# A change to a kernel

A Trainium2 kernel in Tile. Each change is traced through the code before it is run; then its result is given, and at the end why.

## The inputs

From the reference program:

~~~python
kernel_name = 'mk_seq_postln_d1_jaxref_r4_c9e7ab'
_drawn_inputs = setup_inputs
def setup_inputs(seed: int=0):
    np.random.seed(seed)
    _w = jnp.asarray
    def _L0_attn_setup():
        import jax, jax.numpy as jnp
        import numpy as np
        B, T, D_MODEL, D_STATE = (8, 512, 256, 64)
        key = jax.random.key(seed)
        ks = jax.random.split(key, 11)
        def lecun(k, shape):
            fan_in = shape[0]
            return jax.random.normal(k, shape, jnp.float32) / jnp.sqrt(jnp.float32(fan_in))
        return {'x': jax.random.normal(ks[0], (B, T, D_MODEL), jnp.float32), 'W_in': lecun(ks[1], (D_MODEL, D_STATE)), 'b_in': jnp.zeros((D_STATE,), jnp.float32), 'W_gate': lecun(ks[2], (D_MODEL, D_MODEL)), 'b_gate': jnp.zeros((D_MODEL,), jnp.float32), 'A': lecun(ks[3], (D_STATE, D_STATE)), 'Bm': lecun(ks[4], (D_STATE, D_STATE)), 'C': lecun(ks[5], (D_MODEL, D_STATE)), 'D': lecun(ks[6], (D_MODEL, D_STATE)), 'W_out': lecun(ks[7], (D_MODEL, D_MODEL)), 'b_out': jnp.zeros((D_MODEL,), jnp.float32)}
    _L0_attn_in = _L0_attn_setup()
    def _L0_ffn_setup():
        import jax, jax.numpy as jnp
        import numpy as np
        def _binarize(w):
            alpha = jax.lax.stop_gradient(jnp.mean(jnp.abs(w), axis=1, keepdims=True))
            bw = alpha * jnp.sign(w)
            return w + jax.lax.stop_gradient(bw - w)
        key = jax.random.key(seed)
        k1, k2, k3, k4, k5 = jax.random.split(key, 5)
        D, H = (256, 1024)
        x = jax.random.normal(k1, (64, 196, D), dtype=jnp.float32)
        w1 = jax.random.normal(k2, (H, D), dtype=jnp.float32) * 0.02
        b1 = jax.random.normal(k3, (H,), dtype=jnp.float32) * 0.02
        w2 = jax.random.normal(k4, (D, H), dtype=jnp.float32) * 0.02
        b2 = jax.random.normal(k5, (D,), dtype=jnp.float32) * 0.02
        return {'x': x, 'w1': w1, 'b1': b1, 'w2': w2, 'b2': b2}
    _L0_ffn_in = _L0_ffn_setup()
    _d = {'L0_attn_x': _L0_attn_in['x'], 'L0_attn_W_in': _L0_attn_in['W_in'], 'L0_attn_b_in': _L0_attn_in['b_in'], 'L0_attn_W_gate': _L0_attn_in['W_gate'], 'L0_attn_b_gate': _L0_attn_in['b_gate'], 'L0_attn_A': _L0_attn_in['A'], 'L0_attn_Bm': _L0_attn_in['Bm'], 'L0_attn_C': _L0_attn_in['C'], 'L0_attn_D': _L0_attn_in['D'], 'L0_attn_W_out': _L0_attn_in['W_out'], 'L0_attn_b_out': _L0_attn_in['b_out'], 'L0_ffn_w1': _L0_ffn_in['w1'], 'L0_ffn_b1': _L0_ffn_in['b1'], 'L0_ffn_w2': _L0_ffn_in['w2'], 'L0_ffn_b2': _L0_ffn_in['b2']}
    _x0 = _d['L0_attn_x']
    _d['L0_attn_x'] = jax.random.normal(jax.random.fold_in(jax.random.key(seed), 1), (2, 4096, 256), dtype=_x0.dtype)
    del _x0
    return _d
def setup_inputs(seed=0):
    import zlib
    import numpy as np
    out = dict(_drawn_inputs(seed))
    spreads = {'L0_attn_b_in': (0.0, 0.52), 'L0_attn_b_gate': (0.0, 0.727), 'L0_attn_b_out': (0.0, 0.1)}
    factors = {'L0_ffn_b1': 8.0, 'L0_ffn_b2': 2.923}
    for name, (base, spread) in spreads.items():
        noise = np.random.default_rng([zlib.crc32(name.encode()), seed]).standard_normal(out[name].shape)
        drawn = base * np.exp(spread * noise) if base else spread * noise
        out[name] = jnp.asarray(drawn.astype(out[name].dtype))
    for name, factor in factors.items():
        out[name] = (out[name] * factor).astype(out[name].dtype)
    return out
~~~

## The kernel

This version passes the check below.

~~~python
from contextlib import ExitStack
import concourse.bass as bass
import concourse.tile as tile
from concourse import mybir
from concourse._compat import with_exitstack
from concourse.masks import make_identity
FP = mybir.dt.float32
FR = mybir.dt.float32r
I32 = mybir.dt.int32
AF = mybir.ActivationFunctionType
ALU = mybir.AluOpType
AX = mybir.AxisListType
PSUM = bass.MemoryType.PSUM
P = 128
B, T, DM, S, H = 2, 4096, 256, 64, 1024
KD = DM // P
KH = H // P
SEG = 64
L = T // SEG
WARM = 48
N = 512
HN = N // 2
SPC = N // SEG
NC = L // SPC
TB = N // P
EPS = 1e-5
TOL = 2.0**-20
TGB = 9
XTB = 8
OB = 1
ROWS = (slice(0, S), slice(S, P))
@with_exitstack
def gated_recurrence_then_binary_ffn(
    ctx: ExitStack,
    tc: tile.TileContext,
    x: bass.AP,
    xT: bass.AP,
    W_in: bass.AP,
    b_in: bass.AP,
    W_gate: bass.AP,
    b_gate: bass.AP,
    AB: bass.AP,
    CD: bass.AP,
    W_out: bass.AP,
    b_out: bass.AP,
    w1: bass.AP,
    w1T: bass.AP,
    b1: bass.AP,
    w2T: bass.AP,
    b2: bass.AP,
    out: bass.AP,
):
    nc = tc.nc
    cp = ctx.enter_context(tc.tile_pool(name="const", bufs=1))
    xp = ctx.enter_context(tc.tile_pool(name="xin", bufs=2))
    wk = ctx.enter_context(tc.tile_pool(name="work", bufs=2))
    sm = ctx.enter_context(tc.tile_pool(name="small", bufs=4))
    p_s = ctx.enter_context(tc.tile_pool(name="p_s", bufs=1, space=PSUM))
    p_m = ctx.enter_context(tc.tile_pool(name="p_m", bufs=1, space=PSUM))
    p_1 = ctx.enter_context(tc.tile_pool(name="p_1", bufs=3, space=PSUM))
    p_2 = ctx.enter_context(tc.tile_pool(name="p_2", bufs=1, space=PSUM))
    st = [cp.tile([P, L + 1, SEG], FP, name=f"st{b}") for b in range(B)]
    h_of = [st[b][ROWS[b]] for b in range(B)]
    u_of = [st[b][ROWS[1 - b]] for b in range(B)]
    w_in = cp.tile([P, KD, S], FP, name="w_in")
    ab = cp.tile([P, B, S], FP, name="ab")
    cd = cp.tile([P, B, DM], FP, name="cd")
    w_gate = cp.tile([P, KD, DM], FP, name="w_gate")
    w_out = cp.tile([P, KD, DM], FP, name="w_out")
    sg1 = cp.tile([P, KD, H], FR, name="sg1")
    sg2 = cp.tile([P, KH, DM], FR, name="sg2")
    bin_c = cp.tile([P, 1], FP, name="bin_c")
    bg_c = cp.tile([P, KD], FP, name="bg_c")
    b1_c = cp.tile([P, KH], FP, name="b1_c")
    al1 = cp.tile([P, KH], FP, name="al1")
    al2 = wk.tile([P, 2, DM], FP, tag="y", name="al2", bufs=1)
    bo_r = cp.tile([P, DM], FP, name="bo_r")
    b2_r = cp.tile([P, DM], FP, name="b2_r")
    al2_r = cp.tile([P, DM], FP, name="al2_r")
    ident = cp.tile([P, P], FP, name="ident")
    ones = cp.tile([P, P], FP, name="ones")
    neg_half = cp.tile([P, TB], FP, name="neg_half")
    cnt = cp.tile([P, 2], FP, name="cnt")
    flag = cp.tile([1, 1], I32, name="flag")
    flag_f = cp.tile([1, 1], FP, name="flag_f")
    x_tiles = {}
    def load_xT(b, c):
        x_tiles[b, c] = xp.tile([P, KD, N], FP, tag="xt", name=f"xt{b}_{c}", bufs=XTB)
        nc.sync.dma_start(out=x_tiles[b, c], in_=xT[b, c])
    u_order = [(i + (L - WARM) // SPC) % NC for i in range(NC)]
    nc.scalar.dma_start(out=w_in, in_=W_in)
    for k in range(KD):
        for b in range(B):
            c = u_order[0]
            if k == 0:
                x_tiles[b, c] = xp.tile([P, KD, N], FP, tag="xt", name=f"xt{b}_{c}", bufs=XTB)
            nc.sync.dma_start(out=x_tiles[b, c][:, k, :], in_=xT[b, c][:, k, :])
    nc.scalar.dma_start(out=bin_c, in_=b_in)
    nc.scalar.dma_start(out=ab, in_=AB)
    nc.scalar.dma_start(out=bg_c, in_=b_gate)
    nc.scalar.dma_start(out=w_gate, in_=W_gate)
    for b in range(B):
        nc.gpsimd.memset(h_of[b][:, L - WARM, :], 0.0)
        nc.gpsimd.memset(h_of[b][:, 0, 0:1], 0.0)
    nc.gpsimd.memset(ones, 1.0)
    nc.gpsimd.memset(neg_half, -0.5)
    make_identity(nc, ident)
    nc.scalar.activation(flag_f, neg_half[0:1, 0:1], AF.Gelu)
    nc.vector.tensor_scalar(bg_c, bg_c, 0.5, None, ALU.mult)
    def u_chunk(c):
        ps = p_1.tile([P, N], FP, tag="h", name=f"ps_u{c}")
        for k in range(KD):
            for i in range(2):
                for b in range(B):
                    nc.tensor.matmul(
                        ps[ROWS[1 - b], bass.ts(i, HN)],
                        w_in[:, k, :],
                        x_tiles[b, c][:, k, bass.ts(i, HN)],
                        start=k == 0 and i == 0,
                        stop=k == KD - 1,
                        skip_group_check=True,
                    )
                if k == KD - 1 and i == 1:
                    for b in range(B):
                        r = ROWS[1 - b]
                        nc.vector.tensor_scalar(
                            u_of[b][:, bass.ts(c, SPC), :].rearrange("p j k -> p (j k)"),
                            ps[r, :],
                            bin_c[r, :],
                            None,
                            ALU.add,
                        )
                yield
    p_h = p_s.tile([P, SEG], FP, name="ps_s")
    def steps(j):
        for b in range(B):
            nc.tensor.matmul(
                p_h[ROWS[b], :], ab[:, b, :], st[b][:, j, :], start=True, stop=True
            )
        for b in range(B):
            nc.scalar.activation(h_of[b][:, j + 1, :], p_h[ROWS[b], :], AF.Tanh)
    def first_states():
        for b in range(B):
            nc.scalar.copy(h_of[b][:, 0, 1:SEG], h_of[b][:, L, 0 : SEG - 1])
    def compare():
        d = cp.tile([P, SEG - 1], FP, name="d")
        for b in range(B):
            r = ROWS[b]
            nc.vector.tensor_sub(d[r, :], h_of[b][:, L, 0 : SEG - 1], h_of[b][:, 0, 1:SEG])
        nc.vector.tensor_mul(d, d, d)
        nc.vector.tensor_scalar(d, d, TOL * TOL, None, ALU.is_le)
        nc.vector.tensor_reduce(cnt[:, 0:1], d, AX.X, ALU.add)
    def count():
        ps = p_1.tile([P, N], FP, tag="h", name="ps_cnt")
        nc.tensor.matmul(ps[0:1, 0:1], ones[:, 0:1], cnt[:, 0:1], start=True, stop=True)
        nc.vector.tensor_copy(flag, ps[0:1, 0:1])
    def load_weights():
        nc.sync.dma_start(out=cd, in_=CD)
        nc.sync.dma_start(out=w_out, in_=W_out)
        nc.sync.dma_start(out=bo_r, in_=b_out.partition_broadcast(P))
        nc.sync.dma_start(out=b2_r, in_=b2.partition_broadcast(P))
        nc.sync.dma_start(out=b1_c, in_=b1)
    def halve_weights():
        nc.vector.tensor_scalar(w_out, w_out, 0.5, None, ALU.mult)
        nc.vector.tensor_scalar(bo_r, bo_r, 0.5, None, ALU.mult)
    def signs(dst, src, nm):
        for i in range(2):
            neg = wk.tile([P, N], FP, tag="xlo", name=f"neg{nm}_{i}")
            nc.vector.tensor_scalar(neg, src[:, bass.ts(i, N)], 0.0, None, ALU.is_lt)
            nc.vector.scalar_tensor_tensor(
                dst[:, bass.ts(i, N)], src[:, bass.ts(i, N)], 0.0, neg, ALU.is_gt, ALU.subtract
            )
    w_tiles = {}
    def load_w(n):
        half = bass.ts(n % 2, KH // 2)
        if n < 2:
            t = wk.tile([P, H], FP, tag="h", name=f"w1t{n}")
            nc.sync.dma_start(out=t, in_=w1T[:, n, :])
            t2 = wk.tile([P, KH // 2, DM], FP, tag="xhi", name=f"w1n{n}")
            nc.sync.dma_start(out=t2, in_=w1[:, half, :])
            w_tiles[n] = t, t2
        else:
            t = wk.tile([P, KH // 2, DM], FP, tag="h", name=f"w2t{n}")
            nc.sync.dma_start(out=t, in_=w2T[:, half, :])
            w_tiles[n] = t, None
    def prepare_w(n):
        half = bass.ts(n % 2, KH // 2)
        t, t2 = w_tiles[n]
        if n < 2:
            nc.vector.tensor_reduce(al1[:, half], t2, AX.X, ALU.add, apply_absolute_value=True)
            nc.vector.tensor_scalar(al1[:, half], al1[:, half], 1.0 / DM, None, ALU.mult)
            signs(sg1[:, n, :], t, f"a{n}")
        else:
            nc.vector.tensor_reduce(
                al2[:, n % 2, :],
                t.rearrange("p j d -> p d j"),
                AX.X,
                ALU.add,
                apply_absolute_value=True,
            )
            signs(
                sg2[:, half, :].rearrange("p j d -> p (j d)"),
                t.rearrange("p j d -> p (j d)"),
                f"b{n}",
            )
    def mean_w2():
        ps = p_1.tile([P, N], FP, tag="h", name="ps_al2")
        for i in range(2):
            nc.tensor.matmul(ps[:, :DM], ones, al2[:, i, :], start=i == 0, stop=i == 1)
        nc.vector.tensor_scalar(al2_r, ps[:, :DM], 1.0 / H, None, ALU.mult)
        yield
    def stats(r, name, blocks=range(TB)):
        cut = slice(blocks[0], blocks[-1] + 1)
        bs = sm.tile([P, TB, 6], FP, tag="bs", name=f"bs_{name}")
        mv = sm.tile([P, TB, 2], FP, tag="mv", name=f"mv_{name}")
        rs = sm.tile([P, TB], FP, tag="rs", name=f"rs_{name}")
        for i in blocks:
            nc.vector.bn_stats(bs[:, i, :], r[:, i, :])
        for i in blocks:
            nc.vector.bn_aggr(mv[:, i, :], bs[:, i, :])
        nc.vector.tensor_scalar(rs[:, cut], mv[:, cut, 1], EPS, None, ALU.add)
        nc.gpsimd.tensor_tensor(rs[:, cut], rs[:, cut], neg_half[:, cut], ALU.pow)
        return mv, rs
    waiting = None
    def later(what, *args):
        if waiting is None:
            what(*args)
        else:
            waiting.append((what, args))
    class Chunk:
        def __init__(self, b, c, name, at=lambda a, b, c: a[b, c], x_tile=None):
            self.b, self.c, self.nm, self.at, self.xt = b, c, name, at, x_tile
        def load_x(self):
            self.xt = xp.tile([P, KD, N], FP, tag="xt", name=f"xt_{self.nm}", bufs=XTB)
            nc.sync.dma_start(out=self.xt, in_=self.at(xT, self.b, self.c))
        def load(self):
            b, c, nm = self.b, self.c, self.nm
            self.hu = xp.tile([P, N], FP, tag="hu", name=f"hu{nm}", bufs=3)
            for r, src in (
                (ROWS[b], h_of[b][:, bass.ds(c * SPC + 1, SPC), :]),
                (ROWS[1 - b], u_of[b][:, bass.ds(c * SPC, SPC), :]),
            ):
                nc.sync.dma_start(out=self.hu[r, :], in_=src.rearrange("p j k -> p (j k)"))
            self.xn = xp.tile([P, TB, DM], FP, tag="xn", name=f"xn{nm}", bufs=4)
            nc.sync.dma_start(out=self.xn, in_=self.at(x, b, c))
            nc.gpsimd.tensor_tensor(
                self.xn, self.xn, bo_r.unsqueeze(1).to_broadcast([P, TB, DM]), ALU.add
            )
        def gate(self):
            self.t = wk.tile([P, KD, N], FP, tag="tg", name=f"tg{self.nm}", bufs=TGB)
            for m in range(KD):
                ps = p_1.tile([P, N], FP, tag="h", name=f"ps_g{self.nm}_{m}")
                for k in range(KD):
                    for i in range(2):
                        nc.tensor.matmul(
                            ps[:, bass.ts(i, HN)],
                            w_gate[:, k, bass.ts(m, P)],
                            self.xt[:, k, bass.ts(i, HN)],
                            start=k == 0 and i == 0,
                            stop=k == KD - 1,
                            skip_group_check=True,
                        )
                        if k == KD - 1 and i == 1:
                            later(self.tanh, m, ps)
                        yield
        def tanh(self, m, ps):
            nc.scalar.activation(
                self.t[:, m, :], ps, AF.Tanh, bias=bg_c[:, m : m + 1], scale=0.5
            )
        def mix(self):
            nm, xt_ = self.nm, self.xt
            ps = p_m.tile([P, KD, N], FP, tag="m", name=f"ps_y{nm}")
            for m in range(KD):
                nc.tensor.matmul(
                    ps[:, m, :], cd[:, self.b, bass.ts(m, P)], self.hu, start=True, stop=True
                )
                if m < KD - 1:
                    yield
            d = wk.tile([P, KD, N], FP, tag="y", name=f"d{nm}", bufs=1)
            nc.vector.tensor_sub(d, ps, xt_)
            nc.vector.scalar_tensor_tensor(d, self.t, 1.0, d, ALU.add, ALU.mult)
            y = self.y = self.t
            nc.vector.scalar_tensor_tensor(y, xt_, 2.0, d, ALU.mult, ALU.add)
            yield
        def project(self, half, pool=p_m, tag="m"):
            nm = self.nm
            if half == 0:
                self.ps_z = pool.tile([P, TB, DM], FP, tag=tag, name=f"ps_z{nm}")
            last = (half + 1) * TB // 2 - 1
            for i in range(half * TB // 2, last + 1):
                for k in range(KD):
                    nc.tensor.matmul(
                        self.ps_z[:, i, :],
                        self.y[:, k, bass.ts(i, P)],
                        w_out[:, k, :],
                        start=k == 0,
                        stop=k == KD - 1,
                    )
                if i < last:
                    yield
            if half == 1:
                x1 = self.x1 = self.xn
                nc.vector.scalar_tensor_tensor(x1, self.xn, 2.0, self.ps_z, ALU.mult, ALU.add)
                self.st1 = stats(x1, f"a{nm}")
            yield
        def norm(self):
            mv, rs = self.st1
            nm = sm.tile([P, TB], FP, tag="nm", name=f"nm_{self.nm}")
            nc.vector.scalar_tensor_tensor(nm, mv[:, :, 0], -1.0, rs, ALU.mult, ALU.mult)
            for i in range(TB):
                r = self.x1[:, i, :]
                nc.scalar.activation(r, r, AF.Identity, bias=nm[:, i : i + 1], scale=rs[:, i : i + 1])
            yield
        def turn(self):
            nm = self.nm
            ps = p_m.tile([P, KD, N], FP, tag="m", name=f"ps_t{nm}")
            for k in range(KD):
                for i in range(TB):
                    nc.tensor.transpose(
                        ps[:, k, bass.ts(i, P)], self.x1[:, i, bass.ts(k, P)], ident
                    )
            self.hi = wk.tile([P, KD, N], FR, tag="xhi", name=f"xhi{nm}")
            self.lo = wk.tile([P, KD, N], FR, tag="xlo", name=f"xlo{nm}")
            nc.scalar.copy(self.hi, ps)
            nc.vector.tensor_sub(self.lo, ps, self.hi.bitcast(FP))
            nc.gpsimd.tensor_tensor(
                self.x1, self.x1, b2_r.unsqueeze(1).to_broadcast([P, TB, DM]), ALU.add
            )
            self.h = {}
            yield
        def up(self, g):
            nm = f"{self.nm}_{g}"
            h = wk.tile([P, 2, N], FP, tag="h", name=f"h{nm}")
            for i in range(2):
                j = 2 * g + i
                ps = p_1.tile([P, N], FP, tag="h", name=f"ps_h{nm}_{i}")
                for n, (k, part) in enumerate((k, p) for k in range(KD) for p in (self.hi, self.lo)):
                    nc.tensor.matmul(
                        ps,
                        sg1[:, k, bass.ts(j, P)],
                        part[:, k, :],
                        start=n == 0,
                        stop=n == 2 * KD - 1,
                    )
                nc.scalar.activation(
                    h[:, i, :],
                    ps,
                    AF.Gelu,
                    bias=b1_c[:, j : j + 1],
                    scale=al1[:, j : j + 1],
                )
                if i == 0:
                    yield
            hi = wk.tile([P, 2, N], FR, tag="hhi", name=f"hhi{nm}", bufs=3)
            nc.scalar.copy(hi, h)
            self.h[g] = h, hi
            yield
        def low(self, g):
            h, hi = self.h[g]
            lo = wk.tile([P, 2, N], FR, tag="hlo", name=f"hlo{self.nm}_{g}", bufs=3)
            nc.vector.tensor_sub(lo, h, hi.bitcast(FP))
            self.h[g] = hi, lo
            yield
        def down_part(self, j, tb):
            for part in self.h[j // 2]:
                nc.tensor.matmul(
                    self.ps_o[:, tb, :],
                    part[:, j % 2, bass.ts(tb, P)],
                    sg2[:, j, :],
                    start=j == 0 and part is self.h[j // 2][0] and tb % 2 == 0,
                    stop=j == KH - 1 and part is self.h[j // 2][1],
                    skip_group_check=True,
                )
        def scale(self, blocks=range(TB)):
            cut = slice(blocks[0], blocks[-1] + 1)
            self.o = wk.tile([P, TB, DM], FP, tag="o", name=f"o{self.nm}_{blocks[0]}", bufs=OB)
            row = al2_r.unsqueeze(1).to_broadcast([P, len(blocks), DM])
            nc.vector.tensor_tensor(self.o[:, cut, :], self.ps_o[:, cut, :], row, ALU.mult)
        def add(self, blocks=range(TB)):
            cut = slice(blocks[0], blocks[-1] + 1)
            nc.vector.tensor_add(self.x1[:, cut, :], self.x1[:, cut, :], self.o[:, cut, :])
            self.st2 = stats(self.x1, f"b{self.nm}_{blocks[0]}", blocks)
            yield
        def store(self, blocks=range(TB), of=None):
            cut = slice(blocks[0], blocks[-1] + 1)
            mv, rs = of or self.st2
            for i in blocks:
                r = self.x1[:, i, :]
                nc.vector.tensor_scalar(
                    r, r, mv[:, i, 0:1], rs[:, i : i + 1], ALU.subtract, ALU.mult
                )
            nc.sync.dma_start(
                out=self.at(out, self.b, self.c)[:, cut, :], in_=self.x1[:, cut, :]
            )
            yield
        def down(self, g):
            nm = self.nm
            if g == 0:
                self.ps_o = p_2.tile([P, TB, DM], FP, tag="o", name=f"ps_o{nm}")
            for i in range(2):
                for tb in range(TB):
                    self.down_part(2 * g + i, tb)
                if i == 0:
                    yield
            if g == KH // 2 - 1:
                self.scale()
            yield
        def down_end(self):
            for tb in range(TB):
                one = range(tb, tb + 1)
                for j in range(KH // 2, KH):
                    self.down_part(j, tb)
                self.scale(one)
                before = self.st2 if tb > 0 else None
                yield from self.add(one)
                if tb > 0:
                    yield from self.store(range(tb - 1, tb), before)
            yield from self.store(one)
        def redo(self):
            self.load_x()
            self.load()
            for what, n in (("gate", 0), ("mix", 0), ("project", 2), ("norm", 0), ("turn", 0)):
                for args in [(i,) for i in range(n)] or [()]:
                    for _ in getattr(self, what)(*args):
                        pass
            for g in range(KH // 2):
                for what in (self.up, self.low, self.down):
                    for _ in what(g):
                        pass
            for what in (self.add, self.store):
                for _ in what():
                    pass
    ch = [Chunk(b, c, f"{b}_{c}") for c in range(NC) for b in range(B)]
    COST = {"u": 430, "gate": 430, "mix": 860, "project": 860, "turn": 860, "up": 860, "down": 860}
    plan = [("warm", j) for j in range(L - WARM, L)] + [("main", j) for j in range(L)]
    done = 0
    since = 0
    have_u = set()
    def ready():
        return done < len(plan) and plan[done][1] // SPC in have_u
    def next_steps():
        nonlocal done
        kind, j = plan[done]
        if kind == "main" and j == 0:
            first_states()
        steps(j)
        done += 1
        if done == len(plan):
            compare()
        for what, args in waiting or ():
            what(*args)
        if waiting:
            waiting.clear()
    def emit(what, pieces, pace=2800):
        nonlocal since
        for _ in pieces:
            since += COST.get(what, 0)
            if since >= pace:
                since = min(since - pace, pace // 2)
                if ready():
                    next_steps()
    def do(i, what, *args, pace=2800):
        if not 0 <= i < len(ch):
            return
        if what == "load":
            need = WARM + (ch[i].c + 1) * SPC
            while done < need:
                next_steps()
            ch[i].load()
        elif what == "load_x":
            ch[i].load_x()
        else:
            emit(what, getattr(ch[i], what)(*args), pace)
    def do_u(c, pace):
        emit("u", u_chunk(c), pace)
        have_u.add(c)
    def do_gate(i, pace):
        ch[i].xt = ch[i].xt or x_tiles[ch[i].b, ch[i].c]
        emit("gate", ch[i].gate(), pace)
    def load_both(c):
        for b in range(B):
            load_xT(b, c)
    ET = mybir.EngineType
    with tc.manual_schedule(engines={ET.PE, ET.Activation, ET.DVE}):
        waiting = []
        load_both(3)
        do_u(2, 1 << 30)
        since = 0
        for n, (c, gates, load) in enumerate(
            [
                (3, (4,), (0,)),
                (4, (5,), (4, 5)),
                (5, (0,), (1,)),
                (6, (1,), (6,)),
                (7, (2,), (7,)),
                (0, (3,), ()),
                (1, (), ()),
            ]
        ):
            for m in load:
                load_both(m)
            if n == 1:
                load_weights()
            if 1 <= n < 5:
                load_w(n - 1)
            if n == 3:
                halve_weights()
            if 3 <= n < 7:
                prepare_w(n - 3)
            if n == 0:
                do_gate(gates[0], 583)
                do_u(c, 583)
            else:
                do_u(c, 583)
                for g in gates:
                    do_gate(g, 583)
        do(6, "load_x")
        do(7, "load_x")
        do(8, "load_x")
        do(0, "load")
        do(1, "load")
        do_gate(6, 583)
        emit("", mean_w2())
        do(0, "mix", pace=800)
        do_gate(7, 583)
        do(1, "mix", pace=800)
        do(0, "project", 0, pace=800)
        do(0, "project", 1, pace=800)
        do(1, "project", 0, p_2, "o", pace=800)
        do(1, "project", 1, pace=800)
        do_gate(8, 583)
        while waiting:
            next_steps()
        waiting = None
        do(0, "norm")
        do(2, "load")
        do(0, "turn", pace=800)
        for i in (4, 5):
            do(i, "load_x")
        for c in range(len(ch)):
            do(c + 6, "load_x")
            do(c, "up", 0)
            do(c, "low", 0)
            do(c - 1, "down", 2)
            do(c + 3, "load")
            do(c + 1, "norm")
            do(c + 2, "mix")
            do(c, "up", 1)
            do(c - 1, "down", 3)
            do(c + 1, "turn")
            do(c, "low", 1)
            do(c - 1, "add")
            if c >= 4:
                do(c + 5, "gate")
            do(c, "up", 2)
            do(c, "low", 2)
            do(c - 1, "store")
            do(c, "down", 0)
            do(c + 2, "project", 0)
            do(c, "up", 3)
            do(c, "down", 1)
            do(c, "low", 3)
            do(c + 2, "project", 1)
            if c == len(ch) - 4:
                count()
        do(len(ch) - 1, "down_end")
    hs = [cp.tile([P, L + 1], FP, name=f"hs{b}") for b in range(B)]
    met = nc.values_load(flag, min_val=0, max_val=B * S * (SEG - 1))
    with tc.If(met < B * S * (SEG - 1)):
        for b in range(B):
            nc.vector.memset(hs[b][ROWS[b], L : L + 1], 0.0)
        with tc.For_i(0, SEG, 1) as k:
            for b in range(B):
                nc.vector.tensor_copy(hs[b][ROWS[b], 0:1], hs[b][ROWS[b], L : L + 1])
                nc.vector.tensor_copy(
                    hs[b][ROWS[1 - b], 0:L].unsqueeze(2), u_of[b][:, 0:L, bass.ds(k, 1)]
                )
            for j in range(L):
                for b in range(B):
                    nc.tensor.matmul(
                        p_h[ROWS[b], 0:1], ab[:, b, :], hs[b][:, j : j + 1], start=True, stop=True
                    )
                for b in range(B):
                    nc.scalar.activation(hs[b][ROWS[b], j + 1 : j + 2], p_h[ROWS[b], 0:1], AF.Tanh)
            for b in range(B):
                nc.vector.tensor_copy(
                    h_of[b][:, 1 : L + 1, bass.ds(k, 1)], hs[b][ROWS[b], 1 : L + 1].unsqueeze(2)
                )
        for b in range(B):
            with tc.For_i(0, NC, 1) as c:
                again = Chunk(b, c, f"{b}_s", lambda a, b, c: a[b, bass.ds(c, 1)].squeeze(0))
                again.redo()
def kernel(**inputs):
    import numpy as np
    import concourse.bacc as bacc
    from concourse.bass_utils import run_bass_kernel_spmd
    v = {k.removeprefix("L0_"): np.asarray(a) for k, a in inputs.items()}
    rows = lambda a, n: np.ascontiguousarray(a.reshape(n, P, -1).transpose(1, 0, 2))
    both = lambda a, b: np.stack([np.concatenate([a, b], 0), np.concatenate([b, a], 0)], 1)
    xs = v["attn_x"].reshape(B, SEG, L, DM).transpose(0, 2, 1, 3).reshape(B, NC, N, DM)
    arrays = {
        "x": xs.reshape(B, NC, TB, P, DM).transpose(0, 1, 3, 2, 4),
        "xT": xs.reshape(B, NC, N, KD, P).transpose(0, 1, 4, 3, 2),
        "W_in": rows(v["attn_W_in"], KD),
        "b_in": np.concatenate([v["attn_b_in"]] * 2).reshape(P, 1),
        "W_gate": rows(v["attn_W_gate"], KD),
        "b_gate": v["attn_b_gate"].reshape(KD, P).T,
        "AB": both(v["attn_A"], v["attn_Bm"]),
        "CD": both(v["attn_C"].T, v["attn_D"].T),
        "W_out": rows(v["attn_W_out"], KD),
        "b_out": v["attn_b_out"],
        "w1": rows(v["ffn_w1"], KH),
        "w1T": rows(v["ffn_w1"].T, KD),
        "b1": v["ffn_b1"].reshape(KH, P).T,
        "w2T": rows(v["ffn_w2"].T, KH),
        "b2": v["ffn_b2"],
    }
    arrays = {f"in_{k}": np.ascontiguousarray(a) for k, a in arrays.items()}
    nc = bacc.Bacc("TRN2", target_bir_lowering=False, num_devices=1)
    args = [
        nc.dram_tensor(k, a.shape, mybir.dt.from_np(a.dtype), kind="ExternalInput").ap()
        for k, a in arrays.items()
    ]
    args.append(nc.dram_tensor("out_y", (B, NC, P, TB, DM), FP, kind="ExternalOutput").ap())
    with tile.TileContext(nc) as tc:
        gated_recurrence_then_binary_ffn(tc, *args)
    r = run_bass_kernel_spmd(nc, [arrays], core_ids=[0])
    y = r.results[0]["out_y"].transpose(0, 1, 3, 2, 4).reshape(B, L, SEG, DM)
    return np.ascontiguousarray(y.transpose(0, 2, 1, 3).reshape(B, T, DM))
~~~

## The check

Each version is built for the chip and then run in the instruction-level simulator with its race detector on. The run must end, and the outputs must be finite and agree with the reference within bounds. A version can fail by a data race, a semaphore race, a deadlock, NaN or inf, wrong values, a read of memory that it has not written, or a refusal by the build. The simulator fills memory that was never written with NaN and refuses most reads of bytes that still belong to an earlier tile. Tile gives a tile its slot at its first write; tiles of one tag take their slots in the order in which the code first writes them, while other ready work may be reordered; a deadlock over slots is found when the kernel is built.

## Change 1, to the kernel above

~~~diff
--- before.py
+++ after.py
@@ -227,6 +227,9 @@
             what(*args)
         else:
             waiting.append((what, args))
+            if len(waiting) > 1:
+                what, args = waiting.pop(0)
+                what(*args)
     class Chunk:
         def __init__(self, b, c, name, at=lambda a, b, c: a[b, c], x_tile=None):
             self.b, self.c, self.nm, self.at, self.xt = b, c, name, at, x_tile
@@ -447,6 +450,9 @@
         done += 1
         if done == len(plan):
             compare()
+        if done == WARM + SPC:
+            for b in range(B):
+                ch[b].load()
         for what, args in waiting or ():
             what(*args)
         if waiting:
@@ -480,6 +486,7 @@
     def load_both(c):
         for b in range(B):
             load_xT(b, c)
+    EARLY = 500
     ET = mybir.EngineType
     with tc.manual_schedule(engines={ET.PE, ET.Activation, ET.DVE}):
         waiting = []
@@ -493,8 +500,8 @@
                 (5, (0,), (1,)),
                 (6, (1,), (6,)),
                 (7, (2,), (7,)),
-                (0, (3,), ()),
-                (1, (), ()),
+                (0, (), ()),
+                (1, (3,), ()),
             ]
         ):
             for m in load:
@@ -508,33 +515,31 @@
             if 3 <= n < 7:
                 prepare_w(n - 3)
             if n == 0:
-                do_gate(gates[0], 583)
-                do_u(c, 583)
+                do_gate(gates[0], EARLY)
+                do_u(c, EARLY)
             else:
-                do_u(c, 583)
+                do_u(c, EARLY)
                 for g in gates:
-                    do_gate(g, 583)
-        do(6, "load_x")
-        do(7, "load_x")
-        do(8, "load_x")
-        do(0, "load")
-        do(1, "load")
-        do_gate(6, 583)
-        emit("", mean_w2())
-        do(0, "mix", pace=800)
-        do_gate(7, 583)
-        do(1, "mix", pace=800)
-        do(0, "project", 0, pace=800)
-        do(0, "project", 1, pace=800)
-        do(1, "project", 0, p_2, "o", pace=800)
-        do(1, "project", 1, pace=800)
-        do_gate(8, 583)
+                    do_gate(g, EARLY)
+        for i in (6, 7, 8):
+            do(i, "load_x")
+        do_gate(6, EARLY)
+        assert done >= WARM + SPC
+        do(0, "mix", pace=850)
+        do_gate(7, 850)
+        do(1, "mix", pace=850)
+        do(0, "project", 0, p_2, "o", pace=850)
+        do(0, "project", 1, pace=850)
+        do(1, "project", 0, pace=850)
+        do(0, "norm")
+        do(1, "project", 1, pace=850)
+        do_gate(8, 850)
         while waiting:
             next_steps()
         waiting = None
-        do(0, "norm")
         do(2, "load")
-        do(0, "turn", pace=800)
+        do(0, "turn", pace=850)
+        emit("", mean_w2())
         for i in (4, 5):
             do(i, "load_x")
         for c in range(len(ch)):
~~~

### Trace

1. Hunks, in order.
 - `later`: once two closures wait, the oldest is run. Touches tanh on PSUM tag "h" (`p_1`, 3 banks) and tag "tg".
 - `next_steps`: at `done == WARM + SPC` (56) it loads `ch[0]` and `ch[1]`. Touches tags "hu" (3) and "xn" (4), `h_of`, `u_of`, `bo_r`.
 - `EARLY = 500` replaces pace 583.
 - Gate of `ch[3]` moves from the (0, …) entry to the (1, …) entry. Touches `x_tiles[1, 1]`, "tg".
 - The tail is rewritten: explicit loads and the first `mean_w2()` go; an assert comes; pace 850; chunk 0 projects into `p_2` "o" and chunk 1 into `p_m` "m"; `norm` moves up; `mean_w2()` now follows `turn` of chunk 0. Touches "o", "m", "h", and `al2`, which carries tag "y" of `wk`.

2. `later`. Can a deferred tanh hold a bank that PE needs? `waiting.pop(0)` leaves at most one pending closure, so at most one of the three "h" banks waits on an unemitted tanh. The other two belong to `ps_u` or `ps_g` tiles whose DVE or ACT readers are already emitted. A new first matmul needs one bank, so it can always get one. `while waiting: next_steps()` empties the last entry before `waiting = None`. Closed by the pop.

3. Pace 500 and the assert. Each u or gate piece adds 430. From zero: 430 no step; 860 steps and leaves min(360, 250) = 250; 680 leaves 180; 610 leaves 110; 540 leaves 40; 470 no step. So pieces 1, 6, 11, … give none, four of five attempt one.
 First entry: gate 4 (8 pieces) gives 6 steps, u(3) (4 pieces) gives 2, then piece 12 finds plan[8], j = 24, in chunk 3 before `have_u.add(3)`, so it is skipped. `done` = 8.
 Then pieces 13–24 give 10 (18), 25–36 give 9 (27), 37–48 give 10 (37), 49–60 give 10 (47). Pieces 61–64 are u(0): one step to 48, then plan[48] is main j = 0 in chunk 0, not ready. Pieces 65–76: u(1) gives 3 (51), gate 3 gives 6 (57). Pieces 77–84, gate 6, give 7: `done` = 64. The assert `done >= WARM + SPC` holds.

4. The early load. `done` becomes 56 inside gate 3, so the state writes for main j = 0..7 exist. `ch[0].load()` reads `h_of[b][:, 1:9]`, written by those eight steps, and `u_of[b][:, 0:8]`, written by `u_chunk(0)` at the previous entry. `bo_r` was loaded at n = 1 and halved at n = 3. The first `hu` and `xn` tiles take 2 of 3 and 2 of 4 slots; `do(2, "load")` takes the third. The equality fires once, as `done` rises by one. Every reader follows its writer in emission, so Tile orders them.

5. Gate 3 later. `x_tiles[1, 1]` was loaded at n = 2 and is still needed by `mix` of chunk 3, so its slot was not to be freed earlier in either version. "tg" receives tiles for 4, 5, 0, 1, 2, 3, 6, 7, 8: nine for `TGB = 9`. For "xt", eight slots hold (0,·) and (1,·), four in all; the four others are free of chunks 6 and 7 after their u pieces, and take `load_x` of 6, 7, 8. `load_x` of 4 and 5 needs one more slot, which `mix` of chunk 0 or 1 yields if those mixes run. That condition leads to step 7.

6. PSUM of the tail. `p_s` 1 bank, `p_m` 2, `p_1` 3, `p_2` 2: eight, unchanged. `ps_z0` goes to "o", `ps_z1` to "m" after `ps_y1` has been read by `tensor_sub(d, ps, xt_)`. `norm` of chunk 0 follows its `stats` in `project(1)`. Nothing in the bank assignment itself blocks.

7. Tag "y". `al2 = wk.tile([P, 2, DM], FP, tag="y", name="al2", bufs=1)` and in `mix`, `d = wk.tile([P, KD, N], FP, tag="y", name=f"d{nm}", bufs=1)`: one pool, one tag, one slot. Who holds the slot when `d` of chunk 0 is first written?
 `al2` gets it at its first write, `prepare_w(2)`, which runs at n = 5 (`prepare_w(n - 3)`); `prepare_w(3)` at n = 6 writes the second half. Its only reader is `mean_w2`, by `nc.tensor.matmul(ps[:, :DM], ones, al2[:, i, :], …)`. A tile is released only after all its accessors, so the slot frees after those two matmuls.
 Formerly `emit("", mean_w2())` stood before `do(0, "mix")`, so the reader preceded the first `d` on PE. Now it stands after `do(0, "turn", pace=850)`.

8. Does any engine order let `mean_w2` run early? `tc.manual_schedule(engines={ET.PE, ET.Activation, ET.DVE})` keeps PE and DVE in code order.
 DVE: `tensor_sub(d, ps, xt_)` of mix 0 is the first write of `d`; it needs the slot of `al2`, hence the PE matmuls of `mean_w2`.
 PE: after mix 0 come gate 7, mix 1, then `project(0, …)`, whose `matmul(self.ps_z[:, i, :], self.y[:, k, …], …)` reads `y`. `y` is written by `scalar_tensor_tensor(y, xt_, 2.0, d, …)` on DVE, after the blocked subtraction. `mean_w2` lies behind these projections on PE.
 So DVE waits for PE at `mean_w2`, and PE waits for DVE at project 0. The cycle has no exit: no second "y" slot, and no path where `d` is written without it. Mix 1 alone would queue for the same slot too.

9. Other uses of the move: `al2_r` is first read in `scale`, reached through `down(3)`, well after; this order is harmless.

10. Weighing. Steps 2 to 6 close. Step 8's cycle follows from the code order and depends on no timing, and a slot deadlock is found when the kernel is built. The forecast is a deadlock over the single "y" slot between `al2` and chunk 0's `d`, met at build before any value is computed.

Verdict before the run: it deadlocks (chance of passing: 3 in 100).

### Result

The version deadlocked.

~~~text
DeadlockException: Deadlock detected!
Tile xn0_2_1089 (needed by I-1090, InstDMACopy from kernel.py::248) is waiting for a slot of tag 'xn' of pool 'xin' (bufs=4); all of that tag's slots are held by xn0_0_597, xn0_1_835, xn1_0_603, xn1_1_886.
Tile d0_0_667 (needed by I-668, InstTensorTensor from kernel.py::283) is waiting for a slot of tag 'y' of pool 'work' (bufs=1); all of that tag's slots are held by al2_92.
Tile hu0_2_1086 (needed by I-1088, InstDMACopy from kernel.py::246) is waiting for a slot of tag 'hu' of pool 'xin' (bufs=3); all of that tag's slots are held by hu0_1_832, hu1_0_600, hu1_1_883.
Tile ps_y1_0_704 (needed by I-705, InstMatmult from kernel.py::277) is waiting for a slot of tag 'm' of pool 'p_m' (bufs=1); all of that tag's slots are held by ps_y0_0_660.
Tile xt_1_3_1043 (needed by I-1044, InstDMACopy from kernel.py::238) is waiting for a slot of tag 'xt' of pool 'xin' (bufs=8); all of that tag's slots are held by xt0_0_143, xt0_1_284, xt1_0_145, xt1_1_286, xt_0_2_860, xt_0_3_864, xt_0_4_616, xt_1_2_862.
If the tiles on a line above must be live at the same time, raise bufs= for their tag or give some of them another tag.
  line 630, in kernel: with tile.TileContext(nc) as tc:
~~~

## Trying a fix

Steps 7 and 8 found this fault: `d0_0_667` waits for the one slot of tag 'y', held by `al2_92`. The waits on 'm', 'xt', 'xn' and 'hu' lie downstream of it. A repair must put `mean_w2()` ahead of `project` of chunk 0; before `mix` also spares DVE waiting.

~~~diff
--- before.py
+++ after.py
@@ -526,4 +526,5 @@
         do_gate(6, EARLY)
         assert done >= WARM + SPC
+        emit("", mean_w2())
         do(0, "mix", pace=850)
         do_gate(7, 850)
@@ -540,5 +541,4 @@
         do(2, "load")
         do(0, "turn", pace=850)
-        emit("", mean_w2())
         for i in (4, 5):
             do(i, "load_x")
~~~

Both matmuls that read `al2` now precede the first `d` in code order, so the 'y' slot frees before `mix` needs it. `mean_w2` takes one 'h' bank while at most one deferred tanh holds another of the three. Its cost is zero, so the step count stays. The 'm' and 'o' tiles each have earlier readers emitted. The remaining risk is a fault behind the deadlock, such as in the early loads or the moved `norm`; none shows in the code. Chance of passing: 90 in 100.

The patched version passed the check.

The run confirms that with `mean_w2()` ahead of mix 0 the deadlock is gone and the outputs agree; the patched version was not run on a chip. "must put `mean_w2()` ahead of `project` of chunk 0" is false: PE stops at mix 1, and another tag with a free slot could serve. The patch cures the fault, giving up the later `mean_w2()`. Directly after mix 0 was another place.

## Why change 1 failed

Tile holds a slot until all accessors of its tile are done, and `tc.manual_schedule` keeps PE and DVE in code order. `al2` and `d` of `mix` share tag "y" with `bufs=1`, so the last reader of `al2` has to be reachable on PE without the first `d`. Before the change, `mean_w2` stood ahead of mix 0 and so protected that sharing. The patched version restores this order.

On a chip. The build stops while the instructions are being ordered, so no program exists and nothing reaches a chip.

The trace in hindsight. The forecast was right, and steps 7 and 8 decided it. Step 8 misplaces PE's halt: "PE waits for DVE at project 0". PE stops earlier, at mix 1's first matmul, since `ps_y1_0` waits for tag "m" held by `ps_y0_0`. Step 5 says of the loads of 4 and 5 "needs one more slot, which `mix` of chunk 0 or 1 yields". Neither mix finished, yet `xt_0_2_860` and `xt_1_2_862` hold slots: after the loads of 6, 7 and 8 seven of eight were taken, and gates 6 and 7 freed theirs. The failing run says nothing of the values computed after the early load. The patched version keeps that load and passed the check.

To carry over. When a tile's reader is moved later in a manually ordered section, list the later tiles sharing its tag, and wherever a first write among them needs its slot, check that the reader's engine can reach the reader without waiting, directly or through another engine, for that write.
